# A change to a kernel

A Trainium2 kernel in raw Bass. Each change is traced through the code before it is run; then its result is given, and at the end why.

## The inputs

From the reference program:

~~~python
kernel_name = 'mk_sandwich_d1_jaxref_r4_e9ebc0'
_drawn_inputs = setup_inputs
def setup_inputs(seed: int=0):
    np.random.seed(seed)
    _w = jnp.asarray
    def _L0_attn_setup():
        import jax, jax.numpy as jnp
        import numpy as np
        B, S, HIDDEN = (2, 512, 1024)
        TP = 2
        PART = HIDDEN // TP
        NUM_HEADS = 16 // TP
        HEAD_DIM = PART // NUM_HEADS
        MASKED_BIAS = -10000.0
        key = jax.random.key(seed)
        k_x, k_wq, k_bq, k_wo, k_bo = jax.random.split(key, 5)
        x = jax.random.normal(k_x, (B, S, HIDDEN), dtype=jnp.float32)
        w_qkv = jax.random.normal(k_wq, (3 * PART, HIDDEN), dtype=jnp.float32) * 0.02
        b_qkv = jax.random.normal(k_bq, (3 * PART,), dtype=jnp.float32) * 0.02
        w_o = jax.random.normal(k_wo, (HIDDEN, PART), dtype=jnp.float32) * 0.02
        b_o = jax.random.normal(k_bo, (HIDDEN,), dtype=jnp.float32) * 0.02
        return {'x': x, 'w_qkv': w_qkv, 'b_qkv': b_qkv, 'w_o': w_o, 'b_o': b_o}
    _L0_attn_in = _L0_attn_setup()
    def _L0_ffn_setup():
        import jax, jax.numpy as jnp
        import numpy as np
        RANKS = (8, 16, 32, 64)
        TOPK = 1
        SCALING = 1.0 / 4
        key = jax.random.key(seed)
        ks = jax.random.split(key, 7)
        D_IN, D_OUT, MAX_R, N_RANKS = (1024, 1024, 64, len(RANKS))
        B_, S_ = (4, 512)
        return {'hidden_states': jax.random.normal(ks[0], (B_, S_, D_IN), jnp.float32), 'W': jax.random.normal(ks[1], (D_OUT, D_IN), jnp.float32) * 0.02, 'b': jax.random.normal(ks[2], (D_OUT,), jnp.float32) * 0.02, 'A': jax.random.normal(ks[3], (MAX_R, D_IN), jnp.float32) * 0.02, 'B': jnp.zeros((D_OUT, MAX_R), jnp.float32) + jax.random.normal(ks[4], (D_OUT, MAX_R), jnp.float32) * 0.02, 'gate_w': jax.random.normal(ks[5], (N_RANKS, D_IN), jnp.float32) * 0.02, 'gate_b': jax.random.normal(ks[6], (N_RANKS,), jnp.float32) * 0.02}
    _L0_ffn_in = _L0_ffn_setup()
    _d = {'L0_attn_x': _L0_attn_in['x'], 'L0_attn_w_qkv': _L0_attn_in['w_qkv'], 'L0_attn_b_qkv': _L0_attn_in['b_qkv'], 'L0_attn_w_o': _L0_attn_in['w_o'], 'L0_attn_b_o': _L0_attn_in['b_o'], 'L0_ffn_W': _L0_ffn_in['W'], 'L0_ffn_b': _L0_ffn_in['b'], 'L0_ffn_A': _L0_ffn_in['A'], 'L0_ffn_B': _L0_ffn_in['B'], 'L0_ffn_gate_w': _L0_ffn_in['gate_w'], 'L0_ffn_gate_b': _L0_ffn_in['gate_b']}
    _x0 = _d['L0_attn_x']
    _d['L0_attn_x'] = jax.random.normal(jax.random.fold_in(jax.random.key(seed), 1), (8, 512, 1024), dtype=_x0.dtype)
    del _x0
    return _d
def setup_inputs(seed=0):
    import zlib
    import numpy as np
    out = dict(_drawn_inputs(seed))
    spreads = {}
    factors = {'L0_ffn_b': 3.238, 'L0_ffn_gate_b': 22.242}
    for name, (base, spread) in spreads.items():
        noise = np.random.default_rng([zlib.crc32(name.encode()), seed]).standard_normal(out[name].shape)
        drawn = base * np.exp(spread * noise) if base else spread * noise
        out[name] = jnp.asarray(drawn.astype(out[name].dtype))
    for name, factor in factors.items():
        out[name] = (out[name] * factor).astype(out[name].dtype)
    return out
~~~

## The kernel

This version passes the check below. Parts that the changes do not touch are left out, as marked.

~~~python
from collections import namedtuple
from contextlib import ExitStack
import concourse.bass as bass
from concourse import mybir
ALU = mybir.AluOpType
ACT = mybir.ActivationFunctionType
AX = mybir.AxisListType
F32 = mybir.dt.float32
F32R = mybir.dt.float32r
U32 = mybir.dt.uint32
P = 128
EPS = 1e-5
MASKED = -10000.0
Programs = namedtuple("Programs", "sync gpsimd vector scalar tensor last_transposes last_values last_low", defaults=(None,) * 3)
class Constants:
    def __init__(self, nc, ctx, NG, S):
        def sb(name, shape, dt):
            return ctx.enter_context(nc.sbuf_tensor(name, shape, dt))
# ... lines 19 to 24 left out
class Output:
    AHEAD = 4
    def __init__(self, nc, ctx, whole, S, D, PART, R, NAG):
        def sb(name, shape, dt, c=ctx):
            return c.enter_context(nc.sbuf_tensor(name, shape, dt))
        def sem(name):
            return whole.enter_context(nc.semaphore(name))
# ... lines 32 to 34 left out
        with ExitStack() as early:
            wo_raw = sb("wo_raw", [P, KV, D], F32, early)
# ... lines 37 to 42 left out
        with ExitStack() as early:
            wag_raw = sb("wag_raw", [P, KD, NAG], F32, early)
            B_raw = sb("B_raw", [P, D], F32, early)
# ... lines 46 to 52 left out
        with ExitStack() as early:
            self.z = sb("z", [P, D], F32, early)
            self.xs = [sb("xt0", [P, D], F32, early)]
# ... lines 56 to 64 left out
        row = [[36 + 5 * i + j for j in range(5)] for i in range(6)]
# ... lines 66 to 102 left out
        .rearrange("b p k t -> (b p) k t")
def attention_phase(nc, whole, x, wqkvT, bqk, bv, valsT, wl_late, vals_stored, ps_o, C, W, woT, bo, wagT, BT, gb):
    NB, S, D = x.shape
    E = wqkvT.shape[1]
    PART = E // 3
    HD = 64
    NH = PART // HD
    NPAIR = NH // 2
    KD = D // P
    NT = S // P
    assert NT == 4 and NH == 8 and S == 512
    PT_OFF = [0, 512, 896, 1152]
    PT_N = 1280
    PT_GROUP = [(0, 512), (512, 512), (1024, 256)]
    PT_BLOCKS = [(i, j, PT_OFF[j] + (i - j) * P) for j in range(NT) for i in range(j, NT)]
    S_OFF = {3: 0, 2: 512, 0: 896, 1: 1024}
    PS_OFF = {3: 0, 2: 512, 1: 1024, 0: 1408}
    FLOOR = [896, 1280, 1407]
    WITH_FLOOR = {3: (0, 512), 2: (512, 897), 1: (1024, 1281), 0: (1407, 1536)}
    LOW_AT, DIAGONAL_AT, ROOM = 10, 20, 26
    WHOLE, FIRST, SECOND = range(KD), range(KD // 2), range(KD // 2, KD)
    BETWEEN = [
        ([("v", 0, 0, WHOLE), ("v", 1, 0, WHOLE)], []),
        ([("v", 2, 0, WHOLE)], [("v", 3, 0, WHOLE)]),
        ([("k", 2, 0, FIRST)], [("k", 2, 0, SECOND)]),
        ([("q", 2, 0, FIRST)], [("q", 2, 0, SECOND)]),
        ([("k", 3, 0, FIRST)], [("k", 3, 0, SECOND)]),
        ([("q", 3, 0, FIRST), ("q", 3, 0, SECOND)], [("k", 0, 1, FIRST)]),
        ([("q", 0, 1, FIRST)], [("k", 0, 1, SECOND)]),
        ([("q", 0, 1, SECOND)], [("k", 1, 1, FIRST)]),
        ([("k", 1, 1, SECOND)], [("q", 1, 1, FIRST)]),
        ([("q", 1, 1, SECOND)], []),
    ]
    BETWEEN_LAST = [
        ([("v", 0, 0, WHOLE), ("v", 1, 0, WHOLE)], []),
        ([("v", 2, 0, WHOLE)], [("v", 3, 0, WHOLE)]),
        ([("k", 2, 0, WHOLE)], [("q", 2, 0, WHOLE)]),
        ([("k", 3, 0, WHOLE)], [("q", 3, 0, FIRST)]),
        ([("q", 3, 0, SECOND)], []),
    ]
    TURNED = {2: [(0, 0), None, (0, 1)], 3: [(1, 0), (1, 1), (2, 0)], 4: [(2, 1), (3, 0), (3, 1)]}
    X_SLOT = 5
    BARE = 6
    AHEAD = (1, 2, 3, 6, 7)
    BEHIND = 4
    SLOTS = len(BETWEEN)
    KEPT = KD - 2
    with ExitStack() as ctx:
        def sb(name, shape, dt, c=ctx):
            return c.enter_context(nc.sbuf_tensor(name, shape, dt))
        def sem(name):
            return whole.enter_context(nc.semaphore(name))
        wh_v = sb("wh_v", [P, KD, PART], F32R)
        wl_v = sb("wl_v", [P, KEPT, PART], F32R)
        with ExitStack() as shared:
            x3 = sb("x3", [P, 2, PART], F32, shared)
        wl_v_late = sb("wl_v_late", [P, KD - KEPT, PART], F32R)
        with ExitStack() as early:
            xs = sb("xs", [P, 3, D], F32, early)
        xs_words = sb("xs_words", [P, 3, D], F32R)
        wh = sb("wh", [P, KD, 2 * PART], F32R)
        wl = sb("wl", [P, KD, 2 * PART], F32R)
        xTh = sb("xTh", [P, KD, S], F32R)
        xTl = sb("xTl", [P, KD, S], F32R)
        kst, qst = [], []
        for i in range(2):
            kst.append(sb(f"kst{i}", [P, 2, 2, S], F32R))
            qst.append(sb(f"qst{i}", [P, 2, S], F32R))
        RAW = 5
        with ExitStack() as early:
            raw = sb("raw", [P, RAW, 2 * PART], F32, early)
# ... lines 174 to 182 stand in the diff
        bqk_s = sb("bqk_s", [P, 2 * NPAIR], F32)
        bv_s = sb("bv_s", [HD, NH], F32)
        stats = sb("stats", [P, NT, 12], F32)
        mv = sb("mv", [P, NT, 2], F32)
        var_eps = sb("var_eps", [P, NT], F32)
        rstd = sb("rstd", [P, NT], F32)
        nmean = sb("nmean", [P, NT], F32)
        shift0 = sb("shift0", [P, 1], F32)
        mone = sb("mone", [P, 1], F32)
        hold = sb("hold", [1, 15], F32)
        nm = sb("nm", [P, 2, 4], F32)
        acc = sb("acc", [P, 2, 4], F32)
        wm = sb("wm", [P, 2, 4], F32)
        cw = sb("cw", [P, 2, 4], F32)
        nwm = sb("nwm", [P, 2, 4], F32)
        den = sb("den", [P, 2, 4], F32)
        rden = sb("rden", [P, 2, 4], F32)
        wn = sb("wn", [P, 2, 4], F32R)
        ps_s = ctx.enter_context(nc.psum_tensor("ps_s", [P, 3 * 512], F32))
        ps_j = [ps_o[:, i, :] for i in range(2)]
        ps_t = [ctx.enter_context(nc.psum_tensor(f"ps_t{i}", [P, 512], F32)) for i in range(2)]
        ps_v = ctx.enter_context(nc.psum_tensor("ps_v", [P, 512], F32))
        x_landed = [sem(f"x_landed{i}") for i in range(NT)]
        w_landed = [sem(f"w_landed{i}") for i in range(RAW)]
        bias_landed = sem("bias_landed")
        consts = sem("consts")
        w_hi = sem("w_hi")
        w0_lo = sem("w0_lo")
# ... lines 211 to 216 stand in the diff
        xn_ready = sem("xn_ready")
        t_full = [sem(f"t_full{i}") for i in range(2)]
        t_hi = sem("t_hi")
        t_lo = sem("t_lo")
        x0_full = sem("x0_full")
        x0_hi = sem("x0_hi")
        x0_lo = sem("x0_lo")
        x_full = sem("x_full")
        x_raw = sem("x_raw")
        x_read = sem("x_read")
        x_hi_act = sem("x_hi_act")
        x_hi_pool = sem("x_hi_pool")
        x_lo_dve = sem("x_lo_dve")
        x_lo_pool = sem("x_lo_pool")
        wl_back = sem("wl_back")
        k_full = sem("k_full")
        k_high = sem("k_high")
        k_low = sem("k_low")
        q_full = sem("q_full")
        q_high = sem("q_high")
        q_low = sem("q_low")
        v_full = sem("v_full")
        v_high = sem("v_high")
        v_low = sem("v_low")
        vsum_ready = sem("vsum_ready")
        vsum_high = sem("vsum_high")
        vsum_low = sem("vsum_low")
        totals_full = sem("totals_full")
        totals_high = sem("totals_high")
        totals_low = sem("totals_low")
        k_dup = [sem(f"k_dup{i}") for i in range(2)]
        s_done = sem("s_done")
        held = sem("held")
        mask_done = sem("mask_done")
        nm_ready = sem("nm_ready")
        exp_done = sem("exp_done")
        cw_done = sem("cw_done")
        den_ready = sem("den_ready")
        rden_ready = sem("rden_ready")
        d_ready = sem("d_ready")
        p_begun = sem("p_begun")
        p_ready = sem("p_ready")
        p_moved = [sem(f"p_moved{i}") for i in range(2)]
        ident_turned = sem("ident_turned")
        pv_done = sem("pv_done")
        vlo_done = sem("vlo_done")
        vals_ready = sem("vals_ready")
        next_landed = [sem(f"next_landed{n}") for n in range(len(W.chunks))]
        next_hi = W.next_hi
        next_lo, next_lo_pool = W.next_lo, W.next_lo_pool
        HIGH_ROWS = [PT[:, PT_OFF[j]:PT_OFF[j] + (NT - j) * P] for j in range(NT)]
        LOW_ROWS = [PT[:, LOW_AT * P + PT_OFF[j]:LOW_AT * P + PT_OFF[j] + (NT - j) * P] for j in range(NT)]
        HIGH_GROUPS = [PT[:, o:o + n] for o, n in PT_GROUP]
        LOW_GROUPS = [PT[:, LOW_AT * P + o:LOW_AT * P + o + n] for o, n in PT_GROUP]
        DIAGONALS = [PT[:, (DIAGONAL_AT + 3 * q) * P:(DIAGONAL_AT + 3 * q + 3) * P] for q in range(2)]
        xf = x.rearrange("b s d -> (b s) d")
        vf = valsT.rearrange("b c t -> (b c) t")
        ident, mhalf, eps, vt = C.ident, C.mhalf, C.eps, C.vt
        VSUM_HIGH, VSUM_LOW = totals[:, 0:NH // 2, :], totals[:, NH // 2:, :]
        W_CHUNKS = [[k] for k in range(KD)] + [[k, k + 1] for k in range(0, KD, 2)]
        def wh_chunk(n):
            ks = W_CHUNKS[n]
            return wh[:, ks[0], :] if len(ks) == 1 else wh_v[:, ks[0]:ks[0] + 2, :]
        def wl_chunk(n):
            ks = W_CHUNKS[n]
            if len(ks) == 1:
                return wl[:, ks[0], :]
            return wl_v[:, ks[0]:ks[0] + 2, :] if ks[0] < KEPT else wl_v_late[:, :, :]
        def wl_values(k):
            return wl_v[:, k, :] if k < KEPT else wl_v_late[:, k - KEPT, :]
        def raw_chunk(n):
            return raw[:, n % RAW, :] if n < KD else raw[:, n % RAW, :].rearrange("p (k c) -> p k c", k=2)
        def x_half(t, b, g):
            cols = slice(g * PART, (g + 1) * PART)
# ... lines 291 to 301 left out
        def x0_bank(t, g):
            if t == 1:
                return ps_v if g else ps_s[:, 1024:1536]
            return ps_t[g] if t == 2 else ps_s[:, 512 * g:512 * g + 512]
        X_BANK = {(0, 0): 1, (0, 1): 1, (1, 0): 0, (1, 1): 0, (2, 1): 1, (3, 0): 1, (3, 1): 1}
        def x_bank(t, g):
            return ps_s[:, 0:512] if (t, g) == (2, 0) else ps_j[X_BANK[t, g]]
# ... lines 309 to 312 left out
        def turned(h, place):
            half = TURNED.get(h, [None] * 3)[place]
            return [] if half is None else [half]
        def between(table, h, part, b):
            return [(kind, p, b + ahead, ks) for kind, p, ahead, ks in table[h][part]]
        def sync(sp):
# ... lines 319 to 321 left out
            def dup_k(p, b):
                sp.wait_ge(k_low, 4 * b + p + 1)
                sp.dma_start(kst[p % 2][HD:P, 0, :, :].bitcast(F32), kst[p % 2][0:HD, 0, :, :].bitcast(F32)).then_inc(k_dup[p % 2], 16)
                sp.dma_start(kst[p % 2][0:HD, 1, :, :].bitcast(F32), kst[p % 2][HD:P, 1, :, :].bitcast(F32)).then_inc(k_dup[p % 2], 16)
# ... lines 326 to 328 left out
            def move_p(h, b):
                H, q = 8 * b + h, h % 2
                sp.wait_ge(p_begun, H + 1)
                sp.dma_start(p_words[:, q, 0:S_OFF[0]].bitcast(F32), pr[:, q, 0:S_OFF[0]]).then_inc(p_moved[q], 16)
                sp.wait_ge(p_ready, H + 1)
                sp.dma_start(p_words[:, q, S_OFF[0]:].bitcast(F32), pr[:, q, S_OFF[0]:]).then_inc(p_moved[q], 16)
            def store_vals(h, b):
                sp.wait_ge(vals_ready, 1 + 8 * b + h + 1)
                sp.dma_start(vf[bass.ds(b * PART + h * HD, HD), :], vt[0:HD, :]).then_inc(vals_stored, 16)
# ... lines 338 to 437 left out
        def gpsimd(pool):
# ... lines 439 to 470 left out
            def normalise(h, b):
                q = h % 2
                pool.drain()
                for i in reversed(range(NT)):
                    at = pr[:, q, S_OFF[i]:S_OFF[i] + (i + 1) * P]
# ... lines 476 to 517 left out
            def tile_residual(n):
                pool.wait_ge(W.x_landed[0], 16 * (n + 1))
                for half in range(2):
                    pool.wait_ge(W.z_done, 2 + 2 * n + half + 1)
                    cols = slice(PART * half, PART * half + PART)
# ... lines 523 to 558 left out
            for i in range(NT):
                pool.memset(cnt[:, i:i + 1], float(S - (i + 1) * P)).then_inc(consts, 1)
            pool.memset(wm[:, :, :], 0.0).then_inc(consts, 1)
            pool.memset(ones[:, :].bitcast(F32), 1.0).then_inc(consts, 1)
# ... lines 563 to 572 left out
            for t in range(NT):
# ... lines 574 to 579 left out
        def vector(dve):
# ... lines 581 to 608 left out
            def q_lo(p, b):
                dve.wait_ge(q_high, 4 * b + p + 1)
                for s in range(2):
                    own, other = (slice(0, HD), slice(HD, P)) if s == 0 else (slice(HD, P), slice(0, HD))
                    last = dve.scalar_tensor_tensor(
                        out=qst[p % 2][other, s, :], in0=q_bank(p, b)[own, :], scalar=bqk_s[own, p:p + 1],
                        in1=qst[p % 2][own, s, :].bitcast(F32), op0=ALU.add, op1=ALU.subtract)
                last.then_inc(q_low, 1)
            def k_lo(p, b):
                dve.wait_ge(k_high, 4 * b + p + 1)
                for s in range(2):
                    own = slice(0, HD) if s == 0 else slice(HD, P)
                    last = dve.scalar_tensor_tensor(
                        out=kst[p % 2][own, s, 1, :], in0=k_bank(p, b)[own, :],
                        scalar=bqk_s[own, NPAIR + p:NPAIR + p + 1],
                        in1=kst[p % 2][own, s, 0, :].bitcast(F32), op0=ALU.add, op1=ALU.subtract)
                last.then_inc(k_low, 1)
            def v_lo(t, b):
                dve.wait_ge(v_high, 4 * b + t + 1)
                if t > 0:
                    dve.wait_ge(v_low, 4 * b + t)
                    done = dve.tensor_tensor(vt[:, :], ps_j[t % 2][:, :], vt[:, :], ALU.add)
                    if t == NT - 1:
                        done.then_inc(vsum_ready, 1)
                dve.tensor_tensor(v[:, t, :, HD:2 * HD], ps_j[t % 2][:, :].rearrange("p (h c) -> p h c", h=NH),
                                  v[:, t, :, 0:HD].bitcast(F32), ALU.subtract).then_inc(v_low, 1)
# ... lines 635 to 638 left out
            def totals_lo(b):
                dve.wait_ge(totals_high, b + 1)
                dve.tensor_tensor(totals[:, :, HD:2 * HD], ps_t[1][:, :].rearrange("p (h c) -> p h c", h=NH),
                                  totals[:, :, 0:HD].bitcast(F32), ALU.subtract).then_inc(totals_low, 1)
            def scores_mask(h, b):
# ... lines 644 to 648 left out
                diag = ps_s[:, 384:1536].rearrange("p (i c) -> p i c", c=384)[:, :, 0:P]
                dve.copy_predicated(diag, m.unsqueeze(1).to_broadcast([P, 3, P]),
                                    masked[:, :].unsqueeze(1).to_broadcast([P, 3, P])).then_inc(mask_done, 1)
                dve.copy_predicated(ps_s[:, PS_OFF[0]:PS_OFF[0] + P], m, masked[:, :].to_broadcast([P, P])).then_inc(mask_done, 1)
            def scores_most(h, b):
                H, q = 8 * b + h, h % 2
                dve.wait_ge(mask_done, len(FLOOR) + 2 * H + 2)
                for i in range(NT):
                    lo, hi = WITH_FLOOR[i]
                    last = dve.tensor_reduce(nm[:, q, i:i + 1], ps_s[:, lo:hi], AX.X, ALU.max, negate=True)
# ... lines 659 to 665 left out
            def vals_sum(h, b):
# ... lines 667 to 669 left out
                dve.scalar_tensor_tensor(out=vt[0:HD, :], in0=ps_v[0:HD, :], scalar=bv_s[:, h:h + 1],
                                         in1=vt[HD:P, :], op0=ALU.add, op1=ALU.add).then_inc(vals_ready, 1)
# ... lines 672 to 679 left out
            def tile_out(n, half, statistics=True):
                cols = slice(PART * half, PART * half + PART)
# ... lines 682 to 703 left out
            def tile_low():
                for g in range(2):
                    dve.wait_ge(W.x2_hi, g + 1)
                    dve.tensor_tensor(W.x2Tl[0][:, 4 * g:4 * g + 4, :],
                                      ps_s[:, 512 * g:512 * g + 512].rearrange("p (k t) -> p k t", k=4),
# ... lines 709 to 853 left out
                vals_sum(6, b)
                p_lo(7, 2, b)
                next_low(W.wag[4])
                next_low(W.wag[5])
                next_low(W.wag[6])
                product_statistics(2)
                vals_sum(7, b)
                tile_statistics(1)
            def split_w(n):
                dve.wait_ge(w_hi, n + 1)
                dve.tensor_tensor(wl_chunk(n), raw_chunk(n), wh_chunk(n).bitcast(F32), ALU.subtract)\
                    .then_inc(w_ready, 1)
            for t in range(3):
                layernorm_stats(t, 0)
            layernorm_stats(3, 0)
            for t in range(NT):
                x0_low(t)
            for n in range(1, KD + 2):
                split_w(n)
            dve.wait_ge(bias_landed, 32)
            dve.wait_ge(consts, 15)
            for at in FLOOR:
                dve.memset(ps_s[:, at:at + 1], MASKED).then_inc(mask_done, 1)
            k_lo(0, 0)
            q_lo(0, 0)
            for n in range(KD + 2, len(W_CHUNKS)):
                split_w(n)
            k_lo(1, 0)
            q_lo(1, 0)
            with dve.Fori(0, NB - 1) as b:
                body(b)
            last_body(NB - 1)
        def scalar(act):
            def normalise_x0():
                act.wait_ge(x0_shift, 1)
                for g in range(2):
                    act.activation(x_half(0, 0, g), x_half(0, 0, g), ACT.Identity, scale=rstd[:, 0:1], bias=shift0[:, :])\
                        .then_inc(x0_first, 1)
            def x0_high(t):
                for g in range(2):
                    act.wait_ge(x0_full, 2 * t + g + 1)
                    act.activation(x_place(xTh, t, g), x0_bank(t, g)[:, :].rearrange("p (k t) -> p k t", k=4), ACT.Copy)\
                        .then_inc(x0_hi, 1)
            def x_back(t, g, b):
                act.wait_ge(x_full, 8 * b - 7 + 2 * t + g)
                act.activation(x_half(t, b, g), x_bank(t, g)[:, :], ACT.Copy).then_inc(x_raw, 1)
            def x_high(g, b):
                if g == 0:
                    act.wait_ge(x_read, b)
                else:
                    act.wait_ge(q_full, 4 * b)
                for t in range(4 if g == 0 else 2):
                    act.wait_ge(x_raw, 8 * b - 7 + 2 * t + g)
                    act.activation(x_place(xTh, t, g), x_turned(t, b, g), ACT.Copy).then_inc(x_hi_act, 1)
            def p_hi(h, g, b):
                n = PT_GROUP[g][1] // P
                act.wait_ge(t_full[g % 2], 8 * b + h + 1 if g == 1 else 2 * (8 * b + h) + g // 2 + 1)
                act.activation(HIGH_GROUPS[g], ps_t[g % 2][:, 0:n * P].rearrange("p (n c) -> p n c", n=n), ACT.Copy)\
                    .then_inc(t_hi, 1)
            def vsum_hi(b):
                act.wait_ge(vsum_ready, b + 1)
                act.activation(VSUM_HIGH, vt[:, :].rearrange("p (h c) -> p h c", h=NH // 2), ACT.Copy)\
                    .then_inc(vsum_high, 1)
            def totals_hi(b):
                act.wait_ge(totals_full, b + 1)
                act.activation(totals[:, :, 0:HD], ps_t[1][:, :].rearrange("p (h c) -> p h c", h=NH), ACT.Copy)\
                    .then_inc(totals_high, 1)
            def q_hi(p, b):
                act.wait_ge(q_full, 4 * b + p + 1)
                for s in range(2):
                    own = slice(0, HD) if s == 0 else slice(HD, P)
# ... lines 925 to 930 stand in the diff
                    own = slice(0, HD) if s == 0 else slice(HD, P)
                    last = act.activation(kst[p % 2][own, s, 0, :], k_bank(p, b)[own, :], ACT.Identity,
                                          bias=bqk_s[own, NPAIR + p:NPAIR + p + 1])
                last.then_inc(k_high, 1)
            def v_hi(t, b):
                act.wait_ge(v_full, 4 * b + t + 1)
                if t == 0:
                    act.wait_ge(vals_stored, 16 + 16 * 8 * b)
                    act.activation(vt[:, :], ps_j[0][:, :], ACT.Copy)
                act.activation(v[:, t, :, 0:HD], ps_j[t % 2][:, :].rearrange("p (h c) -> p h c", h=NH), ACT.Copy)\
                    .then_inc(v_high, 1)
            def exps(h, b):
                H, q = 8 * b + h, h % 2
                act.wait_ge(nm_ready, H + 1)
                act.activation(wm[:, q, 0:3], nm[:, q, 0:3], ACT.Exp, bias=masked[:, :])
                for i in range(NT):
                    n = (i + 1) * P
                    last = act.activation(pr[:, q, S_OFF[i]:S_OFF[i] + n], ps_s[:, PS_OFF[i]:PS_OFF[i] + n], ACT.Exp,
                                          bias=nm[:, q, i:i + 1], accum_out=acc[:, q, i:i + 1])
                last.then_inc(exp_done, 1)
            def vals_lo_part(h, b):
                H = 8 * b + h
                act.wait_ge(pv_done, H + 3)
                act.wait_ge(vals_ready, 1 + H)
                act.activation(vt[HD:P, :], ps_v[HD:P, :], ACT.Copy).then_inc(vlo_done, 1)
            def next_high(n):
                what, _, raw_place, hi, _ = W.chunks[n]
                act.wait_ge(next_landed[n], 32 if what == "B" else 16)
                act.activation(hi, raw_place, ACT.Copy).then_inc(next_hi, 1)
            def tile_vals_high(n):
                act.wait_ge(W.v_landed[n % 2], 16 * (n // 2 + 1))
                if n >= 2:
                    act.wait_ge(W.o_full, 2 * n - 2)
                act.activation(W.vh[:, n % 2, :, :], W.vraw[:, n % 2, :, :], ACT.Copy).then_inc(W.v_hi, 1)
            def tile_norm(out_, in_, c, row, done, n=0):
                act.wait_ge(W.ln_ready[c], n + 1)
                if n > 0:
                    act.wait_ge(W.x1_done, 2 * n + 2)
                for half in range(2):
                    cols = slice(PART * half, PART * half + PART)
                    act.activation(out_[:, cols], in_[:, cols], ACT.Identity, scale=W.rstd[row], bias=W.shift[row])\
                        .then_inc(done, 1)
            def tile_high():
                for g in range(2):
                    act.wait_ge(W.x2_full, 2 + g + 1)
                    act.activation(W.x2Th[0][:, 4 * g:4 * g + 4, :],
                                   ps_s[:, 512 * g:512 * g + 512].rearrange("p (k t) -> p k t", k=4), ACT.Copy)\
                        .then_inc(W.x2_hi, 1)
            def body(b):
                n = b + 1
                exps(0, b)
                v_hi(0, b)
                v_hi(1, b)
                exps(1, b)
                v_hi(2, b)
                p_hi(0, 0, b)
                p_hi(0, 1, b)
                v_hi(3, b)
                vsum_hi(b)
                p_hi(0, 2, b)
                totals_hi(b)
                x_back(0, 0, n)
                exps(2, b)
                p_hi(1, 0, b)
                p_hi(1, 1, b)
                vals_lo_part(0, b)
                x_back(0, 1, n)
                k_hi(2, b)
                p_hi(1, 2, b)
                x_back(1, 0, n)
                p_hi(2, 0, b)
# ... lines 1002 to 1115 left out
            def split_w(n):
                act.wait_ge(w_landed[n % RAW], 16 * (n // RAW + 1))
                act.activation(wh_chunk(n), raw_chunk(n), ACT.Copy).then_inc(w_hi, 1)
            act.wait_ge(consts, 15)
            act.activation(C.ident_words[:, :], ident[:, :], ACT.Copy).then_inc(ident_turned, 1)
# ... lines 1121 to 1143 left out
        def values(pe, h, b):
# ... lines 1145 to 1149 left out
            for j in range(NT):
                for rows in (HIGH_ROWS[j], LOW_ROWS[j]):
                    pe.matmul(ps_v[:, j * P:], v[:, j, h, :], rows, start=(j == 0 and rows is HIGH_ROWS[0]), stop=False,
                              skip_group_check=True)
            if h > 0:
                value_totals_spread(pe, h, b)
        def value_totals_spread(pe, h, b):
            H = 8 * b + h
            pe.wait_ge(d_ready, H + 1)
            pe.matmul(ps_v[:, 0:3 * P], totals[:, h, :], DIAGONALS[h % 2], start=False, stop=True,
                      skip_group_check=True).then_inc(pv_done, 1)
        def value_totals(pe, b):
            pe.wait_ge(vsum_low, b + 1)
            pe.wait_ge(t_lo, 3 * 8 * b + 2)
            for part in (VSUM_HIGH, VSUM_LOW):
                last = pe.matmul(ps_t[1][:, :], ones[:, 0:1].to_broadcast([P, P]), part.rearrange("p h c -> p (h c)"),
                                 start=(part is VSUM_HIGH), stop=(part is VSUM_LOW))
            last.then_inc(totals_full, 1)
        def transpose_p(pe, h, g, b, moved=False):
# ... lines 1169 to 1181 left out
            for i, j, at in PT_BLOCKS:
                if o <= at < o + n:
# ... lines 1184 to 1186 left out
                    else:
                        last = pe.transpose(place, pr[:, h % 2, first:first + P], ident[:, :])
# ... lines 1189 to 1193 left out
        def tensor(pe):
# ... lines 1195 to 1230 left out
            def bank_free(kind, p, b, last):
                if kind == "k":
                    if p == 3 and not last:
                        pe.wait_ge(x_raw, 8 * b + 4)
                    elif p == 2:
                        pe.wait_ge(v_low, 4 * b + 3)
                    else:
                        pe.wait_ge(k_low, 4 * b + p)
                elif p == 2 and not last:
                    pe.wait_ge(x_raw, 8 * b + 2)
                elif p == 2:
                    pe.wait_ge(v_low, 4 * b + 4)
                elif p == 3 and not last:
                    pe.wait_ge(x_raw, 8 * b + 8)
                else:
                    pe.wait_ge(q_low, 4 * b + p)
            def project(kind, p, b, ks, last=False):
                ps = (k_bank if kind == "k" else q_bank)(p, b)
                first = isinstance(b, int) and b == 0 and p < 2
                if 0 in ks and not first:
                    bank_free(kind, p, b, last)
                c = (kind == "k") * PART + p * P
                if (kind, p) == ("k", 0) and not first:
                    if ks[0] in (0, 4):
                        pe.wait_ge(x_hi_act, 6 * b - (2 if ks[0] == 0 else 0))
                    if ks[0] == 4:
                        pe.wait_ge(x_hi_pool, 2 * b)
                    for w, xT in ((wh, xTh), (wl, xTh), (wh, xTl)):
                        if xT is xTl and ks[0] in (0, 4):
                            pe.wait_ge(x_lo_dve, 8 + 3 * b - (1 if ks[0] == 0 else 0))
                            pe.wait_ge(x_lo_pool, 5 * b - (3 if ks[0] == 0 else 0))
                        for k in ks:
                            done = pe.matmul(ps[:, :], w[:, k, c:c + P], xT[:, k, :],
                                             start=(k == 0 and w is wh and xT is xTh),
                                             stop=(k == KD - 1 and xT is xTl), skip_group_check=True)
                else:
                    for k in ks:
                        for w, xT in ((wh, xTh), (wh, xTl), (wl, xTh)):
                            done = pe.matmul(ps[:, :], w[:, k, c:c + P], xT[:, k, :],
                                             start=(k == 0 and w is wh and xT is xTh), stop=(k == KD - 1 and w is wl),
                                             skip_group_check=True)
                if KD - 1 in ks:
                    done.then_inc(k_full if kind == "k" else q_full, 1)
                elif KD // 2 - 1 in ks and (kind, p) == ("q", 3):
                    done.then_inc(x_read, 1)
            def chunk(k, w, xT, first=0, last=S):
                for kind, ps in (("k", ps_j[0]), ("q", ps_j[1])):
                    c = (kind == "k") * PART
                    done = pe.matmul(ps[:, first:last], w[:, k, c:c + P], xT[:, k, first:last],
                                     start=(k == first == 0 and w is wh and xT is xTh),
                                     stop=(k == KD - 1 and w is wl), skip_group_check=True)
                    if k == KD - 1 and w is wl:
                        done.then_inc(k_full if kind == "k" else q_full, 1)
            def project_v(t, b, ks):
                if 0 not in ks:
                    pass
                elif t == 0:
                    pe.wait_ge(wl_back, 16 * b + 16)
                    pe.wait_ge(k_low, 4 * b + 2)
                elif t == 1:
                    pe.wait_ge(q_low, 4 * b + 2)
                else:
                    pe.wait_ge(v_low, 4 * b + t - 1)
                for k in ks:
                    w_high = wh_v[:, k, :]
                    for xT, w in ((xTh, w_high), (xTh, wl_values(k)), (xTl, w_high)):
                        done = pe.matmul(ps_j[t % 2][:, :], xT[:, k, t * P:(t + 1) * P], w,
                                         start=(k == 0 and xT is xTh and w is w_high), stop=(k == KD - 1 and xT is xTl))
                if KD - 1 in ks:
                    done.then_inc(v_full, 1)
            def scores(h, b, behind=False):
# ... lines 1302 to 1318 stand in the diff
                    pe.wait_ge(W.v_ready, n + 1)
                    if n == 0:
                        pe.wait_ge(next_lo, W.KV - 1)
                        pe.wait_ge((k_low, q_low)[half], 4 * NB)
                    else:
                        pe.wait_ge(W.y_done, 2 * n - 1 + half)
                for k in ks:
                    if (n, half, k) == (0, 0, W.KV - 1):
                        pe.wait_ge(next_lo_pool, 1)
                    for a, w in ((W.vh, W.woh), (W.vh, W.wol), (W.vl, W.woh)):
                        done = pe.matmul(ps_j[half][:, :], a[:, n % 2, k, :], w[:, k, PART * half:PART * half + PART],
                                         start=(k == 0 and a is W.vh and w is W.woh), stop=(k == W.KV - 1 and a is W.vl))
                if ks[-1] == W.KV - 1:
                    done.then_inc(W.o_full, 1)
            def transpose_tile():
                pe.wait_ge(exp_done, 8 * NB)
                for g in range(2):
                    pe.wait_ge(W.x2n_ready, g + 1)
                    for k in range(4):
                        done = pe.transpose(ps_s[:, 512 * g + k * P:512 * g + (k + 1) * P],
                                            W.x2n[:, (4 * g + k) * P:(4 * g + k + 1) * P], ident[:, :])
                    done.then_inc(W.x2_full, 1)
            def step(kind, p, row, ks, last):
                if kind == "v":
                    project_v(p, row, ks)
                else:
                    project(kind, p, row, ks, last)
            def steps(h, part, b, last=False):
                items = between(BETWEEN_LAST if last else BETWEEN, h, part, b)
                for kind, p, row, ks in items:
                    step(kind, p, row, ks, last)
            def turns(h, place, b):
                for t, g in turned(h, place):
                    transpose_x(t, g, b + 1)
            def half_step(h, part, half, b):
                (kind, p, row, ks), = between(BETWEEN, h, part, b)
                step(kind, p, row, ks[len(ks) // 2 * half:len(ks) // 2 * (half + 1)], False)
            def body(b):
                for h in range(SLOTS):
                    if h < NH and h != BEHIND and h not in AHEAD:
                        scores(h, b)
                    if h == NH + 1:
                        half_step(h, 0, 0, b)
                        transpose_p(pe, NH - 1, 2, b, True)
                        half_step(h, 0, 1, b)
                    else:
                        steps(h, 0, b)
                    if h == BEHIND:
                        scores(h, b, True)
                    if h == 2:
                        value_totals(pe, b)
                    turns(h, 0, b)
                    if h >= 2:
                        values(pe, h - 2, b)
                    if 1 <= h <= NH and h not in (1, BARE, NH):
                        transpose_p(pe, h - 1, 0, b, True)
                        transpose_p(pe, h - 1, 1, b, True)
                    if h == 2:
                        value_totals_spread(pe, 0, b)
                    turns(h, 1, b)
                    if h == 1:
                        half_step(h, 1, 0, b)
                    else:
                        steps(h, 1, b)
                    if h in (1, BARE, NH):
                        transpose_p(pe, h - 1, 0, b, True)
                        transpose_p(pe, h - 1, 1, b, True)
                    if h == 1:
                        half_step(h, 1, 1, b)
                    turns(h, 2, b)
                    if h + 1 in AHEAD:
# ... lines 1390 to 1427 left out
            for t in range(NT - 1):
# ... lines 1429 to 1434 left out
            transpose_x0(NT - 1)
            for _ in range(8):
                pe.transpose(ps_v[:, 0:P], ident[:, :], ident[:, :])
            pe.wait_ge(x0_hi, 2 * NT)
# ... lines 1439 to 1441 left out
            pe.wait_ge(x_lo_dve, 2 * NT)
# ... lines 1443 to 1456 left out
def output_phase(nc, whole, x, valsT, vals_stored, ps_o, C, W, woT, bf, out):
    NB, S, D = x.shape
# ... lines 1459 to 1473 left out
    with ExitStack() as ctx:
        def sb(name, shape, dt, c=ctx):
            return c.enter_context(nc.sbuf_tensor(name, shape, dt))
        def sem(name):
            return whole.enter_context(nc.semaphore(name))
# ... lines 1479 to 1500 left out
        with ExitStack() as early:
            raw1 = sb("raw1", [P, 2, PART], F32, early)
            raw2 = sb("raw2", [P, 2, PART], F32, early)
# ... lines 1504 to 1610 left out
        def gpsimd(pool):
# ... lines 1612 to 1620 left out
            def first_residual(b, i):
                pool.wait_ge(x_landed[(i + 1) % 2], 16 * (2 * b + (i + 3) // 2 if i % 2 else 2 * b + i // 2))
                for half in range(2):
                    pool.wait_ge(z_done, 2 + 2 * (4 * b + i) + half + 1)
                    cols = slice(H * half, H * half + H)
# ... lines 1626 to 1641 left out
            def second_residual(b, i):
                n = 4 * b + i
                for half in range(2):
                    pool.wait_ge(zf_done, 2 + 2 * n + half + 1)
                    cols = slice(H * half, H * half + H)
# ... lines 1647 to 1894 left out
        def scalar(act):
            def scaled(out_, in_, r):
                return act.activation(out_, in_, ACT.Identity, scale=rstd[r], bias=shift[r])
            def first_norm(b, i):
                n = 4 * b + i
                act.wait_ge(ln_ready[0], n + 1)
                for half in range(2):
                    cols = slice(H * half, H * half + H)
                    scaled(y[i % 4][:, cols], y[i % 4][:, cols], row(0, i)).then_inc(z_done, 1)
            def plane_top(which):
                top = SUMS[which][0]
                act.wait_ge(plane_sum[which], 1)
                if which == 3:
                    act.wait_ge(o_full, 2 * (2 * AHEAD))
                    for c in range(2):
                        last = act.activation(top[:, c, :], spare[c][:, :], ACT.Copy)
                else:
                    last = act.activation(top, RAW[which], ACT.Copy)
                last.then_inc(plane_high, 1)
            def first_top(b, i):
# ... lines 1915 to 1919 left out
                act.activation(rooms[:, 0, :, :], PAIR_RAW[:, 0, 0, :, :], ACT.Copy).then_inc(first_high, 1)
                act.wait_ge(sums_ready, p + 1)
                act.activation(rooms[:, 1:3, :, :], as_chunks(S21, 2), ACT.Copy).then_inc(first_high, 1)
                act.activation(rooms[:, 3, :, :], as_chunks(S3)[:, 0, :, :], ACT.Copy).then_inc(first_high, 1)
            def second_top(b, i):
# ... lines 1925 to 1928 left out
                act.activation(rooms[:, 0:2, :, :], PAIR_RAW[:, :, 1, :, :], ACT.Copy)
                act.activation(rooms[:, 2, :, :], as_chunks(S4)[:, 0, :, :], ACT.Copy).then_inc(second_high, 1)
            def second_norm(b, i):
# ... lines 1932 to 1934 left out
                for half in range(2):
                    cols = slice(H * half, H * half + H)
                    scaled(x2n[:, cols], x1[i % 4][:, cols], row(1, i)).then_inc(x2n_ready, 1)
            def x2_high(b, i):
                for g in range(2):
                    act.wait_ge(x2_full, 2 + 2 * (4 * b + i) + g + 1)
                    act.activation(x2Th[i % 2][:, 4 * g:4 * g + 4, :], ps_x[:, g, :].rearrange("p (k t) -> p k t", k=4),
                                   ACT.Copy).then_inc(x2_hi, 1)
            def v_high(b, i):
                act.wait_ge(v_landed[i % 2], 16 * (2 * b + i // 2 + 1))
                act.wait_ge(o_full, 2 * (4 * b + i) - 2)
                act.activation(vh[:, i % 2, :, :], vraw[:, i % 2, :, :], ACT.Copy).then_inc(v_hi, 1)
            def u_transposed(n):
                act.wait_ge(ut_full, n + 1)
                act.activation(uT[:, :], ps_u[:, 0:P], ACT.Copy).then_inc(ut_ready, 1)
            def last_norm(n):
                act.wait_ge(ln_ready[2], n + 1)
                for half in range(2):
                    cols = slice(H * half, H * half + H)
                    scaled(f[:, cols], f[:, cols], row(2, 0)).then_inc(zf_done, 1)
            def last_centre():
                act.wait_ge(minus_mean, 1)
                for half in range(2):
                    cols = slice(H * half, H * half + H)
# ... lines 1959 to 1990 left out
        def tensor(pe, last_transposes, last_values):
            def attention_product(b, i):
                n = 4 * b + i
                pe.wait_ge(v_ready, n + 1)
                for half in range(2):
                    pe.wait_ge(y_done, 2 * n - 1 + half)
                    cols = slice(H * half, H * half + H)
                    for k in range(KV):
                        for a, w in ((vh, woh), (vh, wol), (vl, woh)):
                            last = pe.matmul(ps_o[:, half, :], a[:, i % 2, k, :], w[:, k, cols],
                                             start=(k == 0 and a is vh and w is woh), stop=(k == KV - 1 and a is vl))
                    last.then_inc(o_full, 1)
            def pair_product(room, w, bank, start, stop):
                rooms_h, rooms_l = PAIR_ROOMS
                for k in range(2):
                    for a, part in ((rooms_h, 0), (rooms_h, 1), (rooms_l, 0)):
                        last = pe.matmul(bank, a[:, room, k, :], w[part][:, k, :],
                                         start=(start and k == 0 and a is rooms_h and part == 0),
                                         stop=(stop and k == 1 and a is rooms_l), skip_group_check=True)
# ... lines 2010 to 2055 left out
            def low_rank(banks):
                for g in banks:
                    lo, hi = BANK_COLS[g]
                    for Bp in (Bh, Bl):
                        last = pe.matmul(ps_f[:, g, 0:hi - lo], uT[:, :], Bp[:, lo:hi], start=False,
                                         stop=(Bp is Bl), skip_group_check=True)
                    last.then_inc(f_full, 1)
            def first_ffn():
                xh, xl = x2Th[0], x2Tl[0]
                def add(g, k, a, w):
                    return pe.matmul(ps_f[:, g, 0:GW], a[:, k, :], w[:, k, GW * g:GW * g + GW],
                                     start=(k == 0 and a is xh and w is wagh), stop=False, skip_group_check=True)
# ... lines 2068 to 2092 left out
            def ffn(b, i, last_tiles, first_tiles):
# ... lines 2094 to 2100 left out
                for m, g in enumerate(BANK_ORDER):
                    if first and m == 0:
                        continue
                    cols = slice(GW * g, GW * g + GW)
                    if not first or m > 1:
                        pe.wait_ge(f_done, 3 * n + m + 1)
                    for k in range(KD // 2 if first and m == 1 else 0, KD):
                        for a, w in ((xh, wagh), (xh, wagl), (xl, wagh)):
                            last = pe.matmul(ps_f[:, g, 0:GW], a[:, k, :], w[:, k, cols],
                                             start=(k == 0 and a is xh and w is wagh), stop=False,
                                             skip_group_check=True)
# ... lines 2112 to 2148 left out
def build(nc, valsT, wl_late, out, x, wqkvT, bqk, bv, woT, bo, wagT, bf, gb, BT):
    with ExitStack() as whole:
        C = Constants(nc, whole, gb.shape[0], x.shape[1])
        with ExitStack() as room:
# ... lines 2153 to 2179 left out
def kernel(L0_attn_x, L0_attn_w_qkv, L0_attn_b_qkv, L0_attn_w_o, L0_attn_b_o, L0_ffn_W, L0_ffn_b, L0_ffn_A,
# ... lines 2181 to 2187 left out
    part = b_qkv.shape[0] // 3
    arrays = {
        "x": c(x),
        "wqkvT": c(np.asarray(L0_attn_w_qkv).T),
        "bqk": c(b_qkv[:2 * part].reshape(-1, P).T),
        "bv": c(b_qkv[2 * part:].reshape(-1, 64).T),
# ... lines 2194 to 2203 left out
    valsT = nc.dram_tensor("valsT", (x.shape[0], part, x.shape[1]), F32, kind="Internal").ap()
    wl_late = nc.dram_tensor("wl_late", (P, 2, part), F32, kind="Internal").ap()
# ... lines 2206 to 2209 left out
~~~

## The check

Each version is built for the chip and then run in the instruction-level simulator with its race detector on. The run must end, and the outputs must be finite and agree with the reference within bounds. A version can fail by a data race, a semaphore race, a deadlock, NaN or inf, wrong values, a read of memory that it has not written, or a refusal by the build. The simulator fills memory that was never written with NaN and refuses most reads of bytes that still belong to an earlier tile.

## Change 1, to the kernel above

~~~diff
--- before.py
+++ after.py
@@ -174,9 +174,11 @@
         v = sb("v", [P, NT, NH, 2 * HD], F32R)
         PT = sb("PT", [P, ROOM * P], F32R)
         totals = sb("totals", [P, NH, 2 * HD], F32R)
+        q_copy = sb("q_copy", [P, 2, P], F32R)
+        ones = sb("ones", [P, 2], F32R)
+        with ExitStack() as early:
+            pr = sb("pr", [P, 2, PT_N], F32, early)
         p_words = sb("p_words", [P, 2, PT_N], F32R)
-        ones = sb("ones", [P, 2], F32R)
-        pr = sb("pr", [P, 2, PT_N], F32)
         maskf = sb("maskf", [P, P], F32)
         masked = sb("masked", [P, 1], F32)
         cnt = sb("cnt", [P, 4], F32)
@@ -211,6 +213,7 @@
         w_ready = sem("w_ready")
         mv_ready = sem("mv_ready")
         ve_done = sem("ve_done")
+        q_copied = sem("q_copied")
         words_landed = [sem(f"words_landed{i}") for i in range(3)]
         x0_shift = sem("x0_shift")
         x0_first = sem("x0_first")
@@ -925,6 +928,11 @@
                     last = act.activation(qst[p % 2][own, s, :], q_bank(p, b)[own, :], ACT.Identity,
                                           bias=bqk_s[own, p:p + 1])
                 last.then_inc(q_high, 1)
+                act.wait_ge(q_high, 4 * b + p + 1)
+                for s in range(2):
+                    own, other = (slice(0, HD), slice(HD, P)) if s == 0 else (slice(HD, P), slice(0, HD))
+                    last = act.activation(q_copy[other, p % 2, :], qst[p % 2][own, s, 3 * P:4 * P].bitcast(F32), ACT.Copy)
+                last.then_inc(q_copied, 1)
             def k_hi(p, b):
                 act.wait_ge(k_full, 4 * b + p + 1)
                 for s in range(2):
@@ -1302,17 +1310,20 @@
                 H, p, s = 8 * b + h, h // 2, h % 2
                 if h % 2 == 0:
                     pe.wait_ge(q_low, 4 * b + p + 1)
+                    pe.wait_ge(q_copied, 4 * b + p + 1)
                     pe.wait_ge(k_dup[p % 2], 32 * (2 * b + p // 2 + 1))
                 if h > 0:
                     pe.wait_ge(exp_done, H)
                 if behind:
                     pe.wait_ge(x_raw, 8 * b + 5)
-                for i in range(NT):
-                    for part in range(2):
-                        last = pe.matmul(ps_s[:, PS_OFF[i]:PS_OFF[i] + (i + 1) * P],
-                                         qst[p % 2][:, s, i * P:(i + 1) * P],
-                                         kst[p % 2][:, s, part, 0:(i + 1) * P],
-                                         start=(part == 0), stop=(part == 1), skip_group_check=True)
+                own, other = (slice(0, HD), slice(HD, P)) if s == 0 else (slice(HD, P), slice(0, HD))
+                for i in (3, 2, 0, 1):
+                    pe.matmul(ps_s[:, PS_OFF[i]:PS_OFF[i] + (i + 1) * P], qst[p % 2][:, s, i * P:(i + 1) * P],
+                              kst[p % 2][:, s, 0, 0:(i + 1) * P], start=(i != 1), stop=False, skip_group_check=True)
+                for i, rows in ((3, other), (2, own), (1, own), (0, own)):
+                    q_rows = q_copy[other, p % 2, :] if i == 3 else qst[p % 2][own, s, i * P:(i + 1) * P]
+                    last = pe.matmul(ps_s[:, PS_OFF[i]:PS_OFF[i] + (i + 1) * P], q_rows,
+                                     kst[p % 2][rows, s, 1, 0:(i + 1) * P], start=False, stop=True, skip_group_check=True)
                 last.then_inc(s_done, 1)
             def tile_product(n, half, ks):
                 if ks[0] == 0:
~~~

### Trace

1. The hunks in order.
 - Allocation: adds `q_copy` [P, 2, P] F32R. `ones` moves up. `pr` goes into an `early` stack that closes before `p_words`, so `p_words` can take the bytes of `pr`.
 - Semaphore: adds `q_copied`.
 - `q_hi`: adds a self-wait on `q_high`, two ACT copies of `qst[own, s, 3*P:4*P]` into `q_copy[other, p % 2, :]`, and one increment.
 - `scores`: adds a wait on `q_copied`. Four full-height products with k high come first, then four 64-row products with k low. The start flags and order over the three banks of `ps_s` change.

2. Space. `q_copy` takes 2*128*4 = 1024 bytes per partition. `pr` and `p_words` each take 2*1280*4 = 10240, and one is now folded away, so the total falls. `raw` is 5*1024*4 = 20480 bytes. `v` (16384) and the first 4096 of `PT` (13312) cover it, so no moved name falls under `raw`. One more semaphore joins the pool; the full count is not printed, so it cannot be totalled against the 256 on the core, of which some are reserved.

3. `pr` over `p_words`: do the bytes map one to one? Both are [P, 2, 1280] with 4-byte elements, and the first allocation after the early stack closes is `p_words`. `move_p` sends `pr[:, q, 0:S_OFF[0]]` to `p_words[:, q, 0:S_OFF[0]]`, that is 0:896 onto 0:896, then 896:1280 onto itself. Every element maps to its own address, so whatever order descriptors finish in, each byte is rewritten with the value it holds. The two DMAs touch disjoint columns. `xs` and `xs_words` are allocated in the same manner, though their DMA lines are left out.

4. Does the first DMA now write under the Pool? `normalise` walks i = 3, 2, 1, 0. Rows 3 and 2 occupy 0:512 and 512:896. Rows 1 and 0 occupy 1024:1280 and 896:1024. The first DMA waits on `p_begun` and covers 0:896 only; the second waits on `p_ready`. The place of the `p_begun` increment is left out, but the DMA's read of `pr` needed rows 3 and 2 finished, and its write covers exactly the range of that read. No new overlap with Pool writes arises.

5. Does `exps(h + 2)` overwrite bytes that PE still has to transpose for head h? Separate buffers allowed that; shared ones do not. `exps` waits only on `nm_ready`; ACT order can give the protection.
 - Head 2 over head 0: ACT runs `p_hi(0, 2, b)` and only later `exps(2, b)`. `p_hi` with g = 2 waits `t_full[0] >= 2*(8b+0) + 1 + 1`, a count that PE reaches with the last transpose group of head 0. Groups 0 and 1 come earlier on PE.
 - Head 3 over head 1: the printed run after `exps(2, b)` reaches `p_hi(1, 2, b)` and `p_hi(2, 0, b)` with no `exps(3, b)` yet, so the order holds.
 - Heads 4 to 7 and the wrap to the next batch: the ACT lines are left out. On PE, `transpose_p(pe, NH - 1, 2, b, True)` of head 7 stands in slot 9, and `exps(1, b+1)` reuses slot 1. The ACT call of `p_hi(7, 2, b)` must fall in body b unless the pipeline crosses batches; the top of `body` opens with `exps(0, b)` and has no carried `p_hi`. That closes the wrap as far as printed.

6. Non-moved transposes read `pr` directly: `pe.transpose(place, pr[:, h % 2, first:first + P], ident[:, :])`. The body passes True throughout. A non-moved read would clash with a move of the same head; those calls are in left-out lines.

7. `q_hi`. The two high activations precede `last.then_inc(q_high, 1)`. ACT is strict FIFO, so `q_high >= 4b+p+1` means both outputs landed. At b = 0, p = 0 it waits for 1, which its own earlier instruction supplies, so there is no cycle. The copies read own rows of `qst`. Meanwhile DVE `q_lo` writes `qst[p % 2][other, s, :]`: for s = 0 the copy reads rows 0:64 and DVE writes 64:128, and s = 1 mirrors it in the other slab. Disjoint. The engine may read and write SBUF, both operands are 64 partitions by 128, and starts 0 and 64 are quadrant starts. Input and output starts differ, as they do in the DVE form in `q_lo`; the Trainium skill does not state a prohibition for ACT.

8. `q_copy` contents. s = 0 fills rows 64:128 and s = 1 fills rows 0:64. `scores` reads `q_copy[other]` with the same mapping, after `q_copied >= 4b+p+1`. The even head of a pair waits and the odd head follows on PE. For p = 3, b = 1 the value is 8, the eighth call of `q_hi`. The increment sits on the second copy, so both halves are covered.

9. Reuse of `q_copy`. `q_hi(2, b)` rewrites slot 0 after `q_full >= 4b+3`. PE projects q 2 in slot 3, after scores 0 and 1. q 3 ends in slot 5, with scores 3 in `AHEAD`. The next batch's q 0 is in slot 6, after scores 4 (slot 4) and 5 (slot 5). Next q 1 ends in slot 9, after scores 6 and 7. MATMULs complete in program order, so the increment covers the old reads.

10. The arithmetic. `qst[:, s]` has q high in own rows and q low in other rows. `kst[:, s, 0]` holds k high in both halves after `dup_k`, and `kst[:, s, 1]` k low in both. The full product gives qh·kh + ql·kh. The half product gives qh·kl. For i = 3 it uses `q_copy[other]` against `kst[other, s, 1]`, duplicated rows guarded by the `k_dup` wait, and `q_copy` holds columns 3P:4P, the block for i = 3. Only ql·kl is dropped, a product of two rounding residues, far below the retained terms.

11. Start flags. i = 3 starts bank 0 and i = 2 starts bank 1. i = 0 (1408:1536) starts bank 2. Then i = 1 (1024:1280) has start False. Does it add to the previous head's scores? The Trainium skill (PSUM) says `first_mm` clears bits of the whole bank on the written quadrants, and M = 128 covers all four. Bits at 1024:1280 are clear, so i = 1 overwrites. No later start clears bank 2 before the low products add. The floors at 896, 1280 and 1407 keep their data, since only bits are cleared and no output names them.

12. Row tiles. The low products use 64-row tiles: i = 3 on other rows into bank 0, then i = 2, 1, 0 on own rows into banks 1, 2, 2. The PSUM page makes two different row tiles in one bank a collision. Here the other-row tile alone uses bank 0, and the own-row tiles use 1 and 2. The full-height product into bank 0 is three matmuls earlier and shares all row groups with its successors, so it is not a disjoint tile. Both operands of each product start at the same partition, 0 or 64.

13. `s_done` is now on i = 0 rather than i = 3. The i = 3 product is longest, in another row group. Could DVE read bank 0 early? The Trainium skill (TensorE) says tiled MATMULs end in program order and that one increment on the last is sound. This closes it.

14. Weighing. The riskiest new access is `exps(h + 2)` writing bytes that PE reads as `p_words`; `p_hi(h, 2, b)` with its `t_full` wait ahead of it closes the printed heads. Remaining doubt lies in the left-out ACT order, the self-copy DMA and the last body. A race there is the likeliest failure, but the printed lines point to a pass.

Verdict before the run: it passes the check (chance of passing: 77 in 100).

### Result

The version passed the check. It also gave the right result on a Trainium2 chip.

## Why change 1 passed

A near version failed with a data race:

~~~text
PsumBankConflict: PSUM bank conflict (core 0): PE WRITE(ps_s) and the earlier PE WRITE(ps_s) both use PSUM bank 4, partitions 0-31, and nothing orders them: the earlier instruction is PE instruction #146 and engine PE is only synchronized with PE instructions through #92. PSUM collision: two Tensor Engine matmuls from different row tiles (stationary operands at SBUF partitions 64 and 0, tiling mode 64x128) write the same PSUM bank quadrant (partitions 0-127 and 0-127) without ordering. The PE array runs different row tiles of one tiling mode concurrently; on trn2 this is NRT error 1004 (PSUM_COLLISION) at 4 or more fp32 columns per matmul and silently wrong sums at 1-2 columns.
[cut]
~~~

From that version to this one:

~~~diff
--- before.py
+++ after.py
@@ -175,5 +175,5 @@
         PT = sb("PT", [P, ROOM * P], F32R)
         totals = sb("totals", [P, NH, 2 * HD], F32R)
-        q_copy = sb("q_copy", [P, 2, 2 * P], F32R)
+        q_copy = sb("q_copy", [P, 2, P], F32R)
         ones = sb("ones", [P, 2], F32R)
         with ExitStack() as early:
@@ -932,5 +932,5 @@
                 for s in range(2):
                     own, other = (slice(0, HD), slice(HD, P)) if s == 0 else (slice(HD, P), slice(0, HD))
-                    last = act.activation(q_copy[other, p % 2, :], qst[p % 2][own, s, P:3 * P].bitcast(F32), ACT.Copy)
+                    last = act.activation(q_copy[other, p % 2, :], qst[p % 2][own, s, 3 * P:4 * P].bitcast(F32), ACT.Copy)
                 last.then_inc(q_copied, 1)
             def k_hi(p, b):
@@ -1321,6 +1321,6 @@
                     pe.matmul(ps_s[:, PS_OFF[i]:PS_OFF[i] + (i + 1) * P], qst[p % 2][:, s, i * P:(i + 1) * P],
                               kst[p % 2][:, s, 0, 0:(i + 1) * P], start=(i != 1), stop=False, skip_group_check=True)
-                for i, rows in ((3, own), (1, other), (2, other), (0, own)):
-                    q_rows = qst[p % 2][own, s, i * P:(i + 1) * P] if rows is own else q_copy[other, p % 2, (i - 1) * P:i * P]
+                for i, rows in ((3, other), (2, own), (1, own), (0, own)):
+                    q_rows = q_copy[other, p % 2, :] if i == 3 else qst[p % 2][own, s, i * P:(i + 1) * P]
                     last = pe.matmul(ps_s[:, PS_OFF[i]:PS_OFF[i] + (i + 1) * P], q_rows,
                                      kst[p % 2][rows, s, 1, 0:(i + 1) * P], start=False, stop=True, skip_group_check=True)
~~~

It holds because the 64-row products that share a PSUM bank within one `scores` call use one row tile. With `PS_OFF`, i = 0 (1408:1536) and i = 1 (1024:1280) both lie in the third bank of `ps_s`; i = 3 has the first and i = 2 the second. The line `for i, rows in ((3, other), (2, own), (1, own), (0, own)):` puts both products of the third bank on `own` rows. The one product on `other` rows, i = 3 through `q_copy`, is the only 64-row product in its bank.

The near version had `((3, own), (1, other), (2, other), (0, own))`, so i = 1 and i = 0 wrote one bank from different row tiles. For s = 0 their stationary operands start at partitions 64 and 0, as the message says, with tiling mode 64x128. The message names no loop index, so this pair, and bank 4 being the third bank of `ps_s`, are likely.

The rule comes from the message and from the Trainium skill's PSUM page: different row tiles may not write one bank and quadrant at the same time. Disjoint columns do not help, and queue order on PE is not enough. Copying columns `3 * P:4 * P` in `q_hi` lets the odd-one-out be i = 3, which is alone in its bank.

The trace in hindsight. The forecast was right. Step 12 decided it: it applied the row-tile rule and assigned the banks correctly. Step 14 ranked the reuse of `pr` above it, although the near version broke on the banks.

Step 12 is false in "three matmuls earlier": the full-height order is 3, 2, 0, 1, so the i = 3 product is four earlier, with three between. Step 9 is false in "The next batch's q 0 is in slot 6": `BETWEEN` gives FIRST in slot 6 and SECOND in slot 7, still after scores 4 and 5.

Steps 4, 5 and 6 rested partly on left-out lines (the `p_begun` increment, later ACT order, the last body), and step 2 left the semaphore total open. The pass settles these for the runs made; the right result on the chip bears out the partition-shifting ACT copy of step 7.

To carry over. When full-height matmuls are split into 64-row products, list for each its PSUM bank and the start partition of its stationary operand, and check that products in one bank and quadrant with no ordering between them use the same row tile, even when their columns are disjoint.
